# A change to a kernel

A Trainium2 kernel in raw Bass. Each change is traced through the code before it is run; then its result is given, and at the end why.

## The inputs

From the reference program:

~~~python
kernel_name = 'mk_rec_standalone_d1_rec_r8_6c65bb'
~~~

The reference program's inputs, by name, type and shape:

~~~text
r_dense_x: float32 [512, 13]
r_cat_idx: int32 [512, 26]
L0_rec_emb_table: float32 [26, 12500, 128]
L0_rec_Wd1: float32 [13, 512]
L0_rec_bd1: float32 [512]
L0_rec_Wd2: float32 [512, 256]
L0_rec_bd2: float32 [256]
L0_rec_Wdf: float32 [256, 128]
L0_rec_bdf: float32 [128]
L0_rec_Wt1: float32 [479, 1024]
L0_rec_bt1: float32 [1024]
L0_rec_Wt2: float32 [1024, 1024]
L0_rec_bt2: float32 [1024]
L0_rec_Wt3: float32 [1024, 512]
L0_rec_bt3: float32 [512]
L0_rec_Wt4: float32 [512, 256]
L0_rec_bt4: float32 [256]
L0_rec_Wo: float32 [256, 1]
L0_rec_bo: float32 [1]
~~~

## The kernel

This version passes the check below.

~~~python
import concourse.bass as bass
from concourse import mybir
from contextlib import ExitStack
F32 = mybir.dt.float32
F32R = mybir.dt.float32r
I32 = mybir.dt.int32
U32 = mybir.dt.uint32
ALU = mybir.AluOpType
ACT = mybir.ActivationFunctionType
P = 128
N_CAT, N_CONT, E, VOCAB = 26, 13, 128, 12500
BATCH = 512
TILES = BATCH // P
BOT = [N_CONT, 512, 256, E]
NZ = N_CAT + 1
HALF = NZ // 2
PAIRS = NZ * HALF
PAIR_CHUNKS = 3
IC = NZ // PAIR_CHUNKS
PC = IC * HALF
TOP = [PAIRS + E, 1024, 1024, 512, 256]
M1, M2, M3 = (n // P for n in TOP[1:4])
HALF2 = TOP[2] // 2
Q = 4
GROUPS = P // Q
SQ = 32
SETS = 4
SET = P // SETS
BF = P // SET
SET_BLOCKS = 6
BLOCKS = N_CAT
SET_COLUMNS = TILES * SETS * SET_BLOCKS
GROUP_BLOCKS = [4, 3, 4, 2] * 2
NG = len(GROUP_BLOCKS)
GROUP_FROM = [sum(GROUP_BLOCKS[:g]) for g in range(NG)]
ACT_ZT, DVE_ZT = 5, 6
RING = 38
PRODUCTS_2, PRODUCTS_3 = 6 * M1, 3 * M2
FEATURES_1 = [{1: [0], 4: [1]}, {0: [0], 2: [1]}, {0: [0], 1: [1]}, {}]
FEATURES_2 = [{0: [2], 8: [3], 22: [4], 36: [5]}, {0: [2], 4: [3], 20: [4], 32: [5]}, {0: [2], 2: [3], 14: [4], 26: [5], 44: [6]}, {}]
FEATURES_3 = [{2: [6], 10: [7]}, {0: [6], 6: [7]}, {2: [7]}, {}]
GRAMS_1 = [{7: 0}, {5: 0}, {5: 0}, {}]
GRAMS_2 = [{14: 1, 42: 2}, {10: 1, 40: 2}, {8: 1, 34: 2}, {}]
GRAMS_3 = [{16: 3}, {12: 3}, {8: 3}, {}]
PAIRS_AT = [PRODUCTS_3, PRODUCTS_3, 22, None]
TURN_3_AT, LAYER_4_AT = 1, 4
TURN_2 = PRODUCTS_2 // 2 + 6
TURN_2B = 6
SPLIT_LOADS = M1 + M2 // 2
COLS = {}
_at = 0
for _name, _n in (("bd1", 4), ("bd2", 2), ("bdf", 1), ("bt1", M1), ("bo", 1)):
    COLS[_name] = _at
    _at += _n
N_SMALL = _at
ROW2, ROW3, ROW4, ROWO = 0, TOP[2], TOP[2] + TOP[3], TOP[2] + TOP[3] + TOP[4]
N_ROWS = ROWO + TOP[4]
def block_column(t, i):
    u, i = divmod(BLOCKS * t + i, BLOCKS // 2)
    if i == SET_BLOCKS:
        return SET_COLUMNS + u
    return 2 * SET_BLOCKS * u + (i if i < SET_BLOCKS else i - 1)
def group_of(i):
    return max(g for g in range(NG) if GROUP_FROM[g] <= i)
def at_least(engine, sem, n):
    if n > 0:
        engine.wait_ge(sem, n)
def build(nc, x_t, cat_idx, emb, small, rows_in, wd1, wd2, wdf, wt1, wt2, wt3, wt4, out):
    ctx = ExitStack()
    with ctx:
        def sb(name, shape, dt=F32, where=ctx):
            return where.enter_context(nc.sbuf_tensor(name, shape, dt))
        def pb(name, shape, dt=F32):
            return ctx.enter_context(nc.psum_tensor(name, shape, dt))
        def sem(name):
            return ctx.enter_context(nc.semaphore(name))
        w1 = sb("w1", [P, PAIR_CHUNKS, TOP[1]])
        w2h = sb("w2h", [P, M1, TOP[2]], F32R)
        w3h = sb("w3h", [P, M2, TOP[3]], F32R)
        with ExitStack() as whole:
            w2 = sb("w2", [P, M1, TOP[2]], where=whole)
            w3 = sb("w3", [P, M2, TOP[3]], where=whole)
        w2l = sb("w2l", [P, M1, TOP[2]], F32R)
        w3l = sb("w3l", [P, M2, TOP[3]], F32R)
        w4 = sb("w4", [P, M3, TOP[4]])
        sm = sb("sm", [P, N_SMALL])
        bc = sb("bc", [P, N_ROWS])
        rows = sb("rows", [P, RING, E])
        zt = sb("zt", [P, GROUPS, Q, 32])
        xb = sb("xb", [P, NZ + HALF, SQ])
        xp = sb("xp", [P, NZ, HALF])
        raw = sb("raw", [P, 2, HALF2])
        xt = sb("xt", [P, PAIR_CHUNKS, P])
        dense_t = sb("dense_t", [P, BATCH])
        pre = sb("pre", [P, TILES, M1, P])
        ident = sb("ident", [P, P])
        row_of = sb("row_of", [P, TILES * BLOCKS], I32)
        act = sb("act", [P, 2, HALF2])
        a3 = sb("a3", [P, M3, P])
        z4 = sb("z4", [P, 2, TOP[4]])
        logits = sb("logits", [P, P])
        probs = sb("probs", [TILES, P])
        table_warm = sb("table_warm", [P, 1])
        with ExitStack() as start:
            w1d = sb("w1d", [P, TOP[1]], where=start)
            wd2_sb = sb("wd2_sb", [P, 4, BOT[2]], where=start)
            wdf_sb = sb("wdf_sb", [P, 2, BOT[3]], where=start)
            idx = sb("idx", [P, TILES * BLOCKS], I32, where=start)
            idx_clip = sb("idx_clip", [P, TILES * BLOCKS], I32, where=start)
            idx_neg = sb("idx_neg", [P, TILES * BLOCKS], I32, where=start)
            bias_row = sb("bias_row", [1, N_ROWS], where=start)
            ones = sb("ones", [1, P], where=start)
            base = sb("base", [P, TILES * BLOCKS], I32, where=start)
            step = sb("step", [P, SET_COLUMNS], I32, where=start)
            quarter = sb("quarter", [P, 1], where=start)
        a1h = sb("a1h", [P, M1, P], F32R)
        a1l = sb("a1l", [P, M1, P], F32R)
        a2h = sb("a2h", [P, M2, P], F32R)
        a2l = sb("a2l", [P, M2, P], F32R)
        xc = act[:, 0, :][0:N_CONT, :]
        wd1_sb = a3[:].rearrange("p a b -> p (a b)")[0:N_CONT, :]
        flat_pre = pre[:].rearrange("p t m b -> p (t m b)")
        h1 = flat_pre[:, 0:4 * BATCH].rearrange("p (m b) -> p m b", m=4)
        h2 = flat_pre[:, 4 * BATCH:6 * BATCH].rearrange("p (m b) -> p m b", m=2)
        tp = pb("tp", [P, 2, 512])
        gp = pb("gp", [P, 4, 512])
        mp = pb("mp", [P, 2, 512])
        idx_in = sem("idx_in")
        bottom_in = sem("bottom_in")
        small_in = sem("small_in")
        wd2_in = sem("wd2_in")
        w1d_in = sem("w1d_in")
        w1_in = [sem(f"w1_in{c}") for c in range(PAIR_CHUNKS)]
        w4_in = sem("w4_in")
        rows_sem = sem("rows_sem")
        row_ready = sem("row_ready")
        bc_made = sem("bc_made")
        w_in = [sem(f"w_in{n}") for n in range(SPLIT_LOADS)]
        step_made = sem("step_made")
        base_made = sem("base_made")
        ident_made = sem("ident_made")
        zeroed = sem("zeroed")
        idx_step = sem("idx_step")
        gathered = [[sem(f"gathered{p}_{g}") for g in range(NG)] for p in range(2)]
        bot_ready = sem("bot_ready")
        bot_out = sem("bot_out")
        pre_ready = sem("pre_ready")
        pre_out = sem("pre_out")
        w_hi = sem("w_hi")
        w_lo = sem("w_lo")
        ft_ready = sem("ft_ready")
        zt_act = sem("zt_act")
        zt_dve = sem("zt_dve")
        gram_ready = sem("gram_ready")
        xb_ready = sem("xb_ready")
        xp_act = sem("xp_act")
        xp_dve = sem("xp_dve")
        pairs_ready = sem("pairs_ready")
        xt_ready = sem("xt_ready")
        l1_ready = sem("l1_ready")
        l1_out = sem("l1_out")
        a1_hi = sem("a1_hi")
        a1_lo = sem("a1_lo")
        l2_ready = sem("l2_ready")
        a2_hi = sem("a2_hi")
        a2_lo = sem("a2_lo")
        l3_ready = sem("l3_ready")
        raw_ready = sem("raw_ready")
        turned = sem("turned")
        a3_ready = sem("a3_ready")
        l4_ready = sem("l4_ready")
        z4_ready = sem("z4_ready")
        logits_ready = sem("logits_ready")
        logits_turned = sem("logits_turned")
        probs_ready = sem("probs_ready")
        out_done = sem("out_done")
        def bias(name, m):
            return sm[:, COLS[name] + m:COLS[name] + m + 1]
        def grams_by_column(n):
            return gp[:, 0:2, :].rearrange("p k (g j) -> p j (k g)", j=SQ)[:, 0:n, :]
        def pairs_of(i0, n):
            flat = xb[:].rearrange("p a b -> p (a b)")
            return bass.AP(tensor=flat.tensor, offset=flat.offset + (SQ + 1) * i0 + SQ, ap=[list(flat.ap[0]), [SQ + 1, n], [SQ, HALF]])
        def zt_features(j, f0, f1):
            return zt[:].rearrange("p g q f -> p (g q) f")[:, SET * j:SET * (j + 1), f0:f1]
        def transposed(g, n0, nf):
            return gp[:, 2 + g % 2, n0 * SET:(n0 + nf) * SET].rearrange("p (f r) -> p r f", f=nf)
        def turned_bank(t, h):
            if h < 2:
                return tp[:, h, :]
            if t == TILES - 1:
                return tp[:, 0, :] if h == 2 else gp[:, 0, :]
            return gp[:, 0, :]
        def split_weights(n):
            if n < M1:
                return [w[:, n, :] for w in (w2, w2h, w2l)]
            k = 2 * (n - M1)
            return [w[:, k:k + 2, :].rearrange("p k n -> p (k n)") for w in (w3, w3h, w3l)]
        block = ctx.enter_context(nc.Block())
        @block.sync
        def _(sp):
            sp.dma_start(idx[:], cat_idx).then_inc(idx_in, 16)
            sp.dma_start(wd1_sb[:], wd1).then_inc(bottom_in, 16)
            sp.dma_start(xc[:], x_t).then_inc(bottom_in, 16)
            sp.dma_start(sm[:], small).then_inc(small_in, 16)
            sp.dma_start(wd2_sb[:], wd2.rearrange("(k p) n -> p k n", p=P)).then_inc(wd2_in, 16)
            sp.wait_ge(idx_step, 4)
            sp.dma_start(wdf_sb[:], wdf.rearrange("(k p) n -> p k n", p=P)).then_inc(wd2_in, 16)
            def load_to_split(n):
                dst = split_weights(n)[0]
                if n < M1:
                    src = wt2[n * P:(n + 1) * P, :]
                else:
                    k = 2 * (n - M1)
                    src = wt3[k * P:(k + 2) * P, :].rearrange("(k p) n -> p k n", p=P)
                    dst = dst.rearrange("p (k n) -> p k n", k=2)
                sp.dma_start(dst, src).then_inc(w_in[n], 16)
            load_to_split(0)
            sp.dma_start(w1d[:], wt1[PAIRS:PAIRS + E, :]).then_inc(w1d_in, 16)
            for n in range(1, M1):
                if n >= 3:
                    sp.wait_ge(w_in[n - 2], 16)
                load_to_split(n)
            for c in range(PAIR_CHUNKS):
                if c == 0:
                    sp.wait_ge(w_in[M1 - 1], 16)
                else:
                    sp.wait_ge(w1_in[c - 1], 16)
                sp.dma_start(w1[0:PC, c, :], wt1[c * PC:(c + 1) * PC, :]).then_inc(w1_in[c], 16)
            sp.wait_ge(w1_in[2], 16)
            sp.dma_start(bias_row[:], rows_in).then_inc(rows_sem, 16)
            sp.wait_ge(gathered[0][NG - 1], 16 * GROUP_BLOCKS[NG - 1])
            for n in range(M1, SPLIT_LOADS):
                if n > M1:
                    sp.wait_ge(w_in[n - 1], 16)
                load_to_split(n)
            sp.wait_ge(w_in[SPLIT_LOADS - 1], 16)
            sp.dma_start(w4[:], wt4.rearrange("(k p) n -> p k n", p=P)).then_inc(w4_in, 16)
            sp.wait_ge(probs_ready, 1)
            sp.dma_start(out.rearrange("(t p) c -> t (p c)", p=P), probs[:]).then_inc(out_done, 16)
            sp.wait_ge(out_done, 16)
        @block.gpsimd
        def _(pool):
            pool.iota(step[:], pattern=[[0, SETS * TILES], [VOCAB, SET_BLOCKS]], base=0, channel_multiplier=0).then_inc(step_made, 1)
            pool.memset(ident[:], 0.0).then_inc(ident_made, 1)
            pool.wait_ge(ident_made, 1)
            pool.affine_select(out=ident[:], in_=ident[:], compare_op=ALU.not_equal, fill=1.0, base=0,
                               pattern=[[-1, P]], channel_multiplier=1).then_inc(ident_made, 1)
            pool.wait_ge(idx_step, 4)
            for t in range(TILES):
                for i in range(BLOCKS):
                    n = BLOCKS * t + i
                    if n >= RING:
                        before, was = divmod(n - RING, BLOCKS)
                        pool.wait_ge(ft_ready, NG * before + group_of(was) + 1)
                    c = block_column(t, i)
                    pool.indirect_dma_start(
                        out=rows[:, n % RING, :], out_offset=None, in_=emb.rearrange("c v e -> (c v) e"),
                        in_offset=bass.IndirectOffsetOnAxis(ap=row_of[:, c:c + 1].bitcast(U32), axis=0),
                    ).then_inc(gathered[t % 2][group_of(i)], 16)
        @block.tensor
        def _(pe):
            def bottom():
                pe.wait_ge(bottom_in, 32)
                n = 0
                for m in range(4):
                    at_least(pe, bot_out, n - 1)
                    pe.matmul(mp[:, n % 2, :], wd1_sb[:, m * P:(m + 1) * P], xc[:], start=True, stop=True).then_inc(bot_ready, 1)
                    n += 1
                pe.wait_ge(wd2_in, 32)
                for m in range(2):
                    at_least(pe, bot_out, n - 1)
                    for k in range(4):
                        if m == 0:
                            pe.wait_ge(bot_out, k + 1)
                        last = pe.matmul(mp[:, n % 2, :], wd2_sb[:, k, m * P:(m + 1) * P], h1[:, k, :], start=(k == 0), stop=(k == 3))
                    last.then_inc(bot_ready, 1)
                    n += 1
                for k in range(2):
                    pe.wait_ge(bot_out, 4 + k + 1)
                    last = pe.matmul(mp[:, n % 2, :], wdf_sb[:, k, :], h2[:, k, :], start=(k == 0), stop=(k == 1))
                last.then_inc(bot_ready, 1)
            def dense_products(m):
                if m == 0:
                    pe.wait_ge(bot_out, 7)
                elif m >= 2:
                    pe.wait_ge(pre_out, m - 1)
                pe.matmul(mp[:, (m + 1) % 2, :], w1d[:, m * P:(m + 1) * P], dense_t[:], start=True, stop=True).then_inc(pre_ready, 1)
            def transpose_features(t, g):
                i0, nb = GROUP_FROM[g], GROUP_BLOCKS[g]
                pe.wait_ge(gathered[t % 2][g], 16 * nb * (t // 2 + 1))
                if g == 2:
                    pe.wait_ge(zt_act, ACT_ZT * t + 1)
                elif g == 3:
                    pe.wait_ge(zt_dve, DVE_ZT * t + 2)
                elif g == 4:
                    pe.wait_ge(zt_act, ACT_ZT * t + 3)
                elif g == 5:
                    pe.wait_ge(zt_dve, DVE_ZT * t + 3)
                elif g == 6:
                    pe.wait_ge(zt_act, ACT_ZT * t + 4)
                elif g == 7:
                    pe.wait_ge(zt_dve, DVE_ZT * t + 5)
                for n in range(nb):
                    last = pe.transpose(gp[:, 2 + g % 2, n * P:(n + 1) * P], rows[:, (BLOCKS * t + i0 + n) % RING, :], ident[:])
                last.then_inc(ft_ready, 1)
            def grams(t, j):
                pe.wait_ge(zt_act, ACT_ZT * t + (2, 3, 4, 5)[j])
                pe.wait_ge(zt_dve, DVE_ZT * t + (1, 3, 4, 6)[j])
                for g in range(GROUPS // SETS * j, GROUPS // SETS * (j + 1)):
                    for q in range(Q):
                        c = SQ * (g % 16)
                        last = pe.matmul(gp[SQ * q:SQ * (q + 1), g // 16, c:c + NZ], zt[:, g, q, :], zt[:, g, q, 0:NZ], start=True, stop=True)
                if j == SETS - 1:
                    last.then_inc(gram_ready, 1)
            def bias_rows(c):
                if c == 0:
                    pe.wait_ge(rows_sem, 16)
                    pe.wait_ge(zeroed, 3)
                elif c >= 2:
                    pe.wait_ge(bc_made, c - 1)
                pe.matmul(tp[:, c % 2, :], ones[:], bias_row[:, c * 512:(c + 1) * 512], start=True, stop=True).then_inc(row_ready, 1)
            def transpose_pairs(t):
                for c in range(PAIR_CHUNKS):
                    if c == 0:
                        pe.wait_ge(xp_act, t + 1)
                        pe.wait_ge(xb_ready, 2 * (t + 1))
                    if c == 1:
                        pe.wait_ge(xp_dve, t + 1)
                    src = xp[:, IC * c:IC * (c + 1), :].rearrange("p i d -> p (i d)")
                    last = pe.transpose(gp[0:PC, 1, c * P:(c + 1) * P], src, ident[:])
                last.then_inc(pairs_ready, 1)
            def layer_1(t):
                for m in range(M1):
                    for g in FEATURES_1[t].get(m, ()):
                        transpose_features(t + 1, g)
                    if m in GRAMS_1[t]:
                        grams(t + 1, GRAMS_1[t][m])
                    if m == 0:
                        pe.wait_ge(xt_ready, t + 1)
                    for k in range(PAIR_CHUNKS):
                        last = pe.matmul(tp[:, m // 4, (m % 4) * P:(m % 4 + 1) * P], w1[0:PC, k, m * P:(m + 1) * P], xt[0:PC, k, :],
                                         start=(k == 0), stop=(k == PAIR_CHUNKS - 1))
                    if m % 4 == 3:
                        last.then_inc(l1_ready, 1)
                    if t >= 1 and m == TURN_3_AT:
                        turn(t - 1, 2)
                    if t >= 1 and m == LAYER_4_AT:
                        layer_4(t - 1)
            def turn(t, h):
                pe.wait_ge(raw_ready, 3 * t + h + 1)
                for c in range(4):
                    last = pe.transpose(turned_bank(t, h)[:, c * P:(c + 1) * P], raw[:, h % 2, c * P:(c + 1) * P], ident[:])
                last.then_inc(turned, 1)
            def layer_2(t):
                if t == 0:
                    pe.wait_ge(w_lo, M1)
                for n in range(PRODUCTS_2):
                    for g in FEATURES_2[t].get(n, ()):
                        transpose_features(t + 1, g)
                    if n in GRAMS_2[t]:
                        grams(t + 1, GRAMS_2[t][n])
                    if n == PRODUCTS_2 // 2:
                        at_least(pe, z4_ready, t)
                    if n == TURN_2:
                        turn(t, 0)
                    h, k, part = n // (3 * M1), n % (3 * M1) // 3, n % 3
                    cols = slice(h * HALF2, (h + 1) * HALF2)
                    if h == 0 and k % 4 == 0 and part == 0:
                        pe.wait_ge(a1_hi, 2 * t + k // 4 + 1)
                    if h == 0 and k % 4 == 0 and part == 2:
                        pe.wait_ge(a1_lo, 2 * t + k // 4 + 1)
                    a, w = ((a1h, w2h), (a1h, w2l), (a1l, w2h))[part]
                    last = pe.matmul(mp[:, h, :], a[:, k, :], w[:, k, cols], start=(k == 0 and part == 0), stop=(k == M1 - 1 and part == 2))
                    if k == M1 - 1 and part == 2:
                        last.then_inc(l2_ready, 1)
            def layer_3(t):
                if t == 0:
                    pe.wait_ge(w_lo, SPLIT_LOADS)
                for n in range(PRODUCTS_3):
                    for g in FEATURES_3[t].get(n, ()):
                        transpose_features(t + 1, g)
                    if n in GRAMS_3[t]:
                        grams(t + 1, GRAMS_3[t][n])
                    if n == PAIRS_AT[t]:
                        transpose_pairs(t + 1)
                    if n == TURN_2B:
                        turn(t, 1)
                    k, part = n // 3, n % 3
                    if k % 4 == 0 and part == 0:
                        pe.wait_ge(a2_hi, 2 * t + k // 4 + 1)
                    if k % 4 == 0 and part == 2:
                        pe.wait_ge(a2_lo, 2 * t + k // 4 + 1)
                    a, w = ((a2h, w3h), (a2h, w3l), (a2l, w3h))[part]
                    last = pe.matmul(mp[:, 0, :], a[:, k, :], w[:, k, :], start=(n == 0), stop=(n == PRODUCTS_3 - 1))
                last.then_inc(l3_ready, 1)
            def layer_4(t):
                if t == 0:
                    pe.wait_ge(w4_in, 16)
                for k in range(M3):
                    if t < TILES - 1 and k == 0:
                        pe.wait_ge(a3_ready, t + 1)
                    if t == TILES - 1 and k % 2 == 0:
                        pe.wait_ge(a3_ready, t + 1 + k // 2)
                    last = pe.matmul(mp[:, 1, 0:TOP[4]], a3[:, k, :], w4[:, k, :], start=(k == 0), stop=(k == M3 - 1))
                last.then_inc(l4_ready, 1)
            bottom()
            pe.wait_ge(ident_made, 2)
            transpose_features(0, 0)
            transpose_features(0, 1)
            pe.wait_ge(w1d_in, 16)
            for m in range(2):
                dense_products(m)
            grams(0, 0)
            for m in range(2, 4):
                dense_products(m)
            transpose_features(0, 2)
            for m in range(4, M1):
                dense_products(m)
            transpose_features(0, 3)
            grams(0, 1)
            transpose_features(0, 4)
            transpose_features(0, 5)
            grams(0, 2)
            transpose_features(0, 6)
            for c in range(4):
                bias_rows(c)
            transpose_features(0, 7)
            grams(0, 3)
            transpose_pairs(0)
            for c in range(PAIR_CHUNKS):
                pe.wait_ge(w1_in[c], 16)
            pe.wait_ge(pre_out, M1)
            pe.wait_ge(bc_made, 4)
            for t in range(TILES - 1):
                layer_1(t)
                layer_2(t)
                layer_3(t)
                if PAIRS_AT[t] == PRODUCTS_3:
                    transpose_pairs(t + 1)
            t = TILES - 1
            layer_1(t)
            layer_2(t)
            layer_3(t)
            for h in range(2):
                pe.wait_ge(raw_ready, 3 * t + 2 + h + 1)
                for c in range(2):
                    last = pe.transpose(turned_bank(t, 2 + h)[:, c * P:(c + 1) * P], raw[:, 0, (2 * h + c) * P:(2 * h + c + 1) * P], ident[:])
                last.then_inc(turned, 1)
            layer_4(t)
            pe.wait_ge(logits_ready, TILES)
            pe.transpose(mp[:, 0, 0:P], logits[:], ident[:]).then_inc(logits_turned, 1)
        @block.scalar
        def _(sc):
            def split_hi(n):
                weights, high, _ = split_weights(n)
                sc.wait_ge(w_in[n], 16)
                sc.copy(high, weights).then_inc(w_hi, 1)
            def bottom_out(n):
                name, m, dst = (("bd1", n, h1[:, n, :]) if n < 4 else ("bd2", n - 4, h2[:, n - 4, :]) if n < 6 else ("bdf", 0, dense_t[:]))
                sc.wait_ge(bot_ready, n + 1)
                sc.activation(dst, mp[:, n % 2, :], ACT.Relu, bias=bias(name, m)).then_inc(bot_out, 1)
            def dense_products_out(m):
                sc.wait_ge(pre_ready, m + 1)
                sc.activation(pre[:, :, m, :], mp[:, (m + 1) % 2, :].rearrange("p (t b) -> p t b", t=TILES), ACT.Identity,
                              bias=bias("bt1", m)).then_inc(pre_out, 1)
            def features(t, g):
                sc.wait_ge(ft_ready, NG * t + g + 1)
                sc.copy(zt_features(g // 2, 0, 16), transposed(g, 0, 16)).then_inc(zt_act, 1)
                if g == 0:
                    if t == 0:
                        sc.wait_ge(bot_out, 7)
                    sc.copy(zt[:, :, :, N_CAT].rearrange("p g q -> p q g"),
                            dense_t[:, t * P:(t + 1) * P].rearrange("p (q g) -> p q g", q=Q)).then_inc(zt_act, 1)
            def pairs_out(t):
                sc.wait_ge(xb_ready, 2 * t + 1)
                sc.copy(xp[:, 0:NZ - HALF, :], pairs_of(0, NZ - HALF)).then_inc(xp_act, 1)
                sc.wait_ge(pairs_ready, t + 1)
                sc.copy(xt[0:PC, :, :].rearrange("p c b -> p (c b)"), gp[0:PC, 1, 0:PAIR_CHUNKS * P]).then_inc(xt_ready, 1)
            def layer_1_hi(t, h):
                sc.wait_ge(l1_out, 2 * t + h + 1)
                sc.activation(a1h[:, 4 * h:4 * h + 4, :].rearrange("p m b -> p (m b)"), act[:, h, :], ACT.Relu).then_inc(a1_hi, 1)
            def layer_2_hi(t, h):
                sc.wait_ge(turned, 3 * t + h + 1)
                sc.activation(a2h[:, 4 * h:4 * h + 4, :].rearrange("p m b -> p (m b)"), tp[:, h, :], ACT.Relu).then_inc(a2_hi, 1)
            def relu_3(t):
                sc.wait_ge(turned, 3 * t + 3)
                sc.activation(a3[:].rearrange("p m b -> p (m b)"), turned_bank(t, 2), ACT.Relu).then_inc(a3_ready, 1)
            def sigmoid():
                sc.wait_ge(logits_turned, 1)
                sc.activation(probs[:], mp[0:TILES, 0, 0:P], ACT.Sigmoid, bias=sm[0:TILES, COLS["bo"]:COLS["bo"] + 1]).then_inc(probs_ready, 1)
            sc.wait_ge(ident_made, 2)
            sc.activation(table_warm[:], ident[:, 0:1], ACT.Sigmoid)
            sc.wait_ge(small_in, 16)
            for n in range(4):
                bottom_out(n)
            split_hi(0)
            split_hi(1)
            bottom_out(4)
            split_hi(2)
            split_hi(3)
            bottom_out(5)
            split_hi(4)
            bottom_out(6)
            sc.wait_ge(zeroed, 2)
            features(0, 0)
            for m in range(4):
                dense_products_out(m)
            features(0, 2)
            for m in range(4, M1):
                dense_products_out(m)
                if m % 2:
                    split_hi(5 + m // 2 - 2)
            features(0, 4)
            split_hi(7)
            features(0, 6)
            pairs_out(0)
            for n in range(M1, SPLIT_LOADS):
                split_hi(n)
            for t in range(TILES - 1):
                for m in range(M1):
                    for g in FEATURES_1[t].get(m, ()):
                        if g % 2 == 0:
                            features(t + 1, g)
                    if t >= 1 and m == TURN_3_AT + 1:
                        relu_3(t - 1)
                    if m == M1 - 3:
                        layer_1_hi(t, 0)
                layer_1_hi(t, 1)
                for n in range(PRODUCTS_2):
                    for g in FEATURES_2[t].get(n, ()):
                        if g % 2 == 0:
                            features(t + 1, g)
                    if n == TURN_2:
                        layer_2_hi(t, 0)
                for n in range(PRODUCTS_3):
                    for g in FEATURES_3[t].get(n, ()):
                        if g % 2 == 0:
                            features(t + 1, g)
                    if n == TURN_2B:
                        layer_2_hi(t, 1)
                pairs_out(t + 1)
            t = TILES - 1
            relu_3(t - 1)
            layer_1_hi(t, 0)
            layer_1_hi(t, 1)
            layer_2_hi(t, 0)
            layer_2_hi(t, 1)
            for h in range(2):
                sc.wait_ge(turned, 3 * t + 2 + h + 1)
                sc.activation(a3[:, 2 * h:2 * h + 2, :].rearrange("p m b -> p (m b)"), turned_bank(t, 2 + h)[:, 0:2 * P], ACT.Relu).then_inc(a3_ready, 1)
            sigmoid()
        @block.vector
        def _(ve):
            for k in range(BF):
                ve.memset(quarter[SET * k:SET * (k + 1), :], float(k * VOCAB)).then_inc(base_made, 1)
                ve.memset(base[SET * k:SET * (k + 1), SET_COLUMNS:], (BF * SET_BLOCKS + k % 2) * VOCAB).then_inc(base_made, 1)
            ve.wait_ge(step_made, 1)
            ve.wait_ge(base_made, 2 * BF)
            ve.tensor_scalar(base[:, 0:SET_COLUMNS], step[:], float(BF), quarter[:], ALU.mult, ALU.add).then_inc(base_made, 1)
            ve.wait_ge(idx_in, 16)
            ve.tensor_scalar(idx_clip[:], idx[:], float(-VOCAB), float(VOCAB - 1), ALU.max, ALU.min).then_inc(idx_step, 1)
            ve.wait_ge(idx_step, 1)
            ve.tensor_scalar(idx_neg[:], idx_clip[:], 0.0, float(VOCAB), ALU.is_lt, ALU.mult).then_inc(idx_step, 1)
            ve.wait_ge(idx_step, 2)
            ve.tensor_tensor(idx[:], idx_clip[:], idx_neg[:], ALU.add).then_inc(idx_step, 1)
            ve.wait_ge(idx_step, 3)
            ve.wait_ge(base_made, 2 * BF + 1)
            ve.tensor_tensor(row_of[:], idx[:], base[:], ALU.add).then_inc(idx_step, 1)
            ve.memset(zt[:, :, :, NZ:SQ], 0.0).then_inc(zeroed, 1)
            ve.memset(logits[:], 0.0).then_inc(zeroed, 1)
            ve.memset(ones[:], 1.0).then_inc(zeroed, 1)
            def split_lo(n):
                weights, high, low = split_weights(n)
                ve.wait_ge(w_hi, n + 1)
                ve.tensor_tensor(low, weights, high.bitcast(F32), ALU.subtract).then_inc(w_lo, 1)
            def features(t, g):
                ve.wait_ge(ft_ready, NG * t + g + 1)
                if g % 4 == 1:
                    ve.tensor_copy(zt_features(g // 2, 16, N_CAT), transposed(g, 0, 10)).then_inc(zt_dve, 1)
                    ve.tensor_copy(zt_features(g // 2 + 1, 24, N_CAT), transposed(g, 10, 2)).then_inc(zt_dve, 1)
                else:
                    ve.tensor_copy(zt_features(g // 2, 16, 24), transposed(g, 0, 8)).then_inc(zt_dve, 1)
            def bias_rows_out(c):
                ve.wait_ge(row_ready, c + 1)
                ve.tensor_copy(bc[:, c * 512:(c + 1) * 512], tp[:, c % 2, :]).then_inc(bc_made, 1)
            def turn_sums(t):
                ve.wait_ge(gram_ready, t + 1)
                for x, n in ((xb[:, 0:NZ, :], NZ), (xb[:, NZ:NZ + HALF, :], HALF)):
                    ve.transpose(x, grams_by_column(n)).then_inc(xb_ready, 1)
                ve.wait_ge(xb_ready, 2 * (t + 1))
                ve.tensor_copy(xp[:, NZ - HALF:NZ, :], pairs_of(NZ - HALF, HALF)).then_inc(xp_dve, 1)
            def layer_1_sum(t, h):
                ve.wait_ge(l1_ready, 2 * t + h + 1)
                ve.tensor_tensor(act[:, h, :], tp[:, h, :], pre[:, t, 4 * h:4 * h + 4, :].rearrange("p m b -> p (m b)"), ALU.add).then_inc(l1_out, 1)
            def layer_1_lo(t, h):
                ve.wait_ge(a1_hi, 2 * t + h + 1)
                ve.scalar_tensor_tensor(out=a1l[:, 4 * h:4 * h + 4, :].rearrange("p m b -> p (m b)"), in0=act[:, h, :], scalar=0.0,
                                        in1=a1h[:, 4 * h:4 * h + 4, :].rearrange("p m b -> p (m b)").bitcast(F32),
                                        op0=ALU.max, op1=ALU.subtract).then_inc(a1_lo, 1)
            def layer_2_sum(t, h):
                ve.wait_ge(l2_ready, 2 * t + h + 1)
                ve.tensor_tensor(raw[:, h, :], mp[:, h, :], bc[:, ROW2 + h * HALF2:ROW2 + (h + 1) * HALF2], ALU.add).then_inc(raw_ready, 1)
            def layer_2_lo(t, h):
                ve.wait_ge(a2_hi, 2 * t + h + 1)
                ve.scalar_tensor_tensor(out=a2l[:, 4 * h:4 * h + 4, :].rearrange("p m b -> p (m b)"), in0=tp[:, h, :], scalar=0.0,
                                        in1=a2h[:, 4 * h:4 * h + 4, :].rearrange("p m b -> p (m b)").bitcast(F32),
                                        op0=ALU.max, op1=ALU.subtract).then_inc(a2_lo, 1)
            def layer_3_sum(t):
                ve.wait_ge(l3_ready, t + 1)
                ve.tensor_tensor(raw[:, 0, :], mp[:, 0, :], bc[:, ROW3:ROW3 + TOP[3]], ALU.add).then_inc(raw_ready, 1)
            def last_layers(t):
                ve.wait_ge(l4_ready, t + 1)
                ve.tensor_tensor(z4[:, 0, :], mp[:, 1, 0:TOP[4]], bc[:, ROW4:ROW4 + TOP[4]], ALU.add).then_inc(z4_ready, 1)
                ve.wait_ge(z4_ready, t + 1)
                ve.scalar_tensor_tensor(out=z4[:, 1, :], in0=z4[:, 0, :], scalar=0.0, in1=bc[:, ROWO:ROWO + TOP[4]], op0=ALU.max,
                                        op1=ALU.mult, accum_out=logits[:, t:t + 1]).then_inc(logits_ready, 1)
            for n in range(5):
                split_lo(n)
            features(0, 1)
            for n in range(5, 7):
                split_lo(n)
            features(0, 3)
            features(0, 5)
            split_lo(7)
            for c in range(4):
                bias_rows_out(c)
            features(0, 7)
            turn_sums(0)
            for n in range(M1, SPLIT_LOADS):
                split_lo(n)
            ve.wait_ge(bc_made, 4)
            for t in range(TILES - 1):
                for m in range(M1):
                    for g in FEATURES_1[t].get(m, ()):
                        if g % 2:
                            features(t + 1, g)
                    if m == M1 // 2:
                        layer_1_sum(t, 0)
                    if m == M1 - 2:
                        layer_1_lo(t, 0)
                    if t >= 1 and m == M1 - 1:
                        last_layers(t - 1)
                layer_1_sum(t, 1)
                layer_1_lo(t, 1)
                for n in range(PRODUCTS_2):
                    if n == PRODUCTS_2 // 2:
                        layer_2_sum(t, 0)
                    for g in FEATURES_2[t].get(n, ()):
                        if g % 2:
                            features(t + 1, g)
                    if n == TURN_2:
                        layer_2_lo(t, 0)
                layer_2_sum(t, 1)
                for n in range(PRODUCTS_3):
                    for g in FEATURES_3[t].get(n, ()):
                        if g % 2:
                            features(t + 1, g)
                    if n == TURN_2B:
                        layer_2_lo(t, 1)
                turn_sums(t + 1)
                layer_3_sum(t)
            t = TILES - 1
            layer_1_sum(t, 0)
            layer_1_lo(t, 0)
            last_layers(t - 1)
            layer_1_sum(t, 1)
            layer_1_lo(t, 1)
            for h in range(2):
                layer_2_sum(t, h)
                layer_2_lo(t, h)
            ve.wait_ge(l3_ready, t + 1)
            for h in range(2):
                ve.tensor_tensor(raw[:, 0, 2 * h * P:2 * (h + 1) * P], mp[:, 0, 2 * h * P:2 * (h + 1) * P],
                                 bc[:, ROW3 + 2 * h * P:ROW3 + 2 * (h + 1) * P], ALU.add).then_inc(raw_ready, 1)
            last_layers(t)
def pair_rows():
    rows = []
    for i in range(NZ):
        for d in range(1, HALF + 1):
            lo, hi = sorted((i, (i + d) % NZ))
            rows.append(lo * (2 * NZ - lo - 1) // 2 + hi - lo - 1)
    return rows
def kernel(**inputs):
    import numpy as np
    import concourse.bacc as bacc
    from concourse.bass_utils import run_bass_kernel_spmd as run
    a = {k.replace("L0_rec_", ""): np.asarray(v) for k, v in inputs.items()}
    small = np.concatenate([np.broadcast_to(a[n], (P, 1)) if n == "bo" else a[n].reshape(-1, P).T for n in COLS], axis=1)
    order = pair_rows() + list(range(PAIRS, PAIRS + E))
    by_set = a["r_cat_idx"].reshape(TILES, Q, SETS, GROUPS // SETS, N_CAT).transpose(0, 2, 3, 1, 4).reshape(TILES, SETS, SET, N_CAT)
    blocks = by_set[..., :BF * SET_BLOCKS].reshape(TILES, SETS, SET, SET_BLOCKS, BF).transpose(4, 2, 0, 1, 3).reshape(P, -1)
    shared = by_set[..., BF * SET_BLOCKS:].reshape(2 * TILES, 2, SET, 2).transpose(1, 3, 2, 0).reshape(P, -1)
    laid_out = {
        "x_t": a["r_dense_x"].T, "cat_idx": np.concatenate([blocks, shared], axis=1), "emb": a["emb_table"], "small": small,
        "rows": np.concatenate([a[n].reshape(1, -1) for n in ("bt2", "bt3", "bt4", "Wo")], axis=1), "wd1": a["Wd1"], "wd2": a["Wd2"], "wdf": a["Wdf"],
        "wt1": a["Wt1"][order], "wt2": a["Wt2"], "wt3": a["Wt3"], "wt4": a["Wt4"],
    }
    nc = bacc.Bacc("TRN2", target_bir_lowering=False, num_devices=1, dynamic_dma_scratch_size=8192)
    arrays, args = {}, []
    for name, x in laid_out.items():
        x = np.ascontiguousarray(x)
        arrays[f"in_{name}"] = x
        args.append(nc.dram_tensor(f"in_{name}", x.shape, mybir.dt.from_np(x.dtype), kind="ExternalInput").ap())
    args.append(nc.dram_tensor("out_0", (BATCH, 1), F32, kind="ExternalOutput").ap())
    build(nc, *args)
    r = run(nc, [arrays], core_ids=[0])
    return r.results[0]["out_0"]
~~~

## The check

Each version is built for the chip and then run in the instruction-level simulator with its race detector on. The run must end, and the outputs must be finite and agree with the reference within bounds. A version can fail by a data race, a semaphore race, a deadlock, NaN or inf, wrong values, a read of memory that it has not written, or a refusal by the build. The simulator fills memory that was never written with NaN and refuses most reads of bytes that still belong to an earlier tile.

## Change 1, to the kernel above

~~~diff
--- before.py
+++ after.py
@@ -36,13 +36,14 @@
 ACT_ZT, DVE_ZT = 5, 6
 RING = 38
 PRODUCTS_2, PRODUCTS_3 = 6 * M1, 3 * M2
-FEATURES_1 = [{1: [0], 4: [1]}, {0: [0], 2: [1]}, {0: [0], 1: [1]}, {}]
-FEATURES_2 = [{0: [2], 8: [3], 22: [4], 36: [5]}, {0: [2], 4: [3], 20: [4], 32: [5]}, {0: [2], 2: [3], 14: [4], 26: [5], 44: [6]}, {}]
-FEATURES_3 = [{2: [6], 10: [7]}, {0: [6], 6: [7]}, {2: [7]}, {}]
-GRAMS_1 = [{7: 0}, {5: 0}, {5: 0}, {}]
-GRAMS_2 = [{14: 1, 42: 2}, {10: 1, 40: 2}, {8: 1, 34: 2}, {}]
-GRAMS_3 = [{16: 3}, {12: 3}, {8: 3}, {}]
-PAIRS_AT = [PRODUCTS_3, PRODUCTS_3, 22, None]
+FEATURES_1 = [{2: [0], 6: [1]}, {0: [0], 2: [1]}, {0: [0], 2: [1]}, {}]
+FEATURES_2 = [{6: [2], 18: [3], 36: [4]}, {0: [2], 8: [3], 22: [4], 38: [5]}, {2: [2], 10: [3], 26: [4], 40: [5]}, {}]
+FEATURES_3 = [{0: [5], 14: [6], 20: [7]}, {2: [6], 12: [7]}, {8: [6], 16: [7]}, {}]
+GRAMS_1 = [{}, {5: 0}, {6: 0}, {}]
+GRAMS_2 = [{2: 0, 26: 1}, {14: 1, 44: 2}, {16: 1, 46: 2}, {}]
+GRAMS_3 = [{6: 2, 23: 3}, {18: 3}, {22: 3}, {}]
+PAIRS_AT = [PRODUCTS_3, PRODUCTS_3, PRODUCTS_3, None]
+FIRST_COLUMNS = 2 * SET_BLOCKS
 TURN_3_AT, LAYER_4_AT = 1, 4
 TURN_2 = PRODUCTS_2 // 2 + 6
 TURN_2B = 6
@@ -108,8 +109,6 @@
             idx = sb("idx", [P, TILES * BLOCKS], I32, where=start)
             idx_clip = sb("idx_clip", [P, TILES * BLOCKS], I32, where=start)
             idx_neg = sb("idx_neg", [P, TILES * BLOCKS], I32, where=start)
-            bias_row = sb("bias_row", [1, N_ROWS], where=start)
-            ones = sb("ones", [1, P], where=start)
             base = sb("base", [P, TILES * BLOCKS], I32, where=start)
             step = sb("step", [P, SET_COLUMNS], I32, where=start)
             quarter = sb("quarter", [P, 1], where=start)
@@ -133,8 +132,7 @@
         w1_in = [sem(f"w1_in{c}") for c in range(PAIR_CHUNKS)]
         w4_in = sem("w4_in")
         rows_sem = sem("rows_sem")
-        row_ready = sem("row_ready")
-        bc_made = sem("bc_made")
+        w_mid = sem("w_mid")
         w_in = [sem(f"w_in{n}") for n in range(SPLIT_LOADS)]
         step_made = sem("step_made")
         base_made = sem("base_made")
@@ -227,12 +225,13 @@
                 else:
                     sp.wait_ge(w1_in[c - 1], 16)
                 sp.dma_start(w1[0:PC, c, :], wt1[c * PC:(c + 1) * PC, :]).then_inc(w1_in[c], 16)
-            sp.wait_ge(w1_in[2], 16)
-            sp.dma_start(bias_row[:], rows_in).then_inc(rows_sem, 16)
             sp.wait_ge(gathered[0][NG - 1], 16 * GROUP_BLOCKS[NG - 1])
+            sp.dma_start(bc[:], bass.AP(tensor=rows_in.tensor, offset=rows_in.offset, ap=[[0, P], [1, N_ROWS]])).then_inc(rows_sem, 16)
             for n in range(M1, SPLIT_LOADS):
-                if n > M1:
-                    sp.wait_ge(w_in[n - 1], 16)
+                if n == M1 + 1:
+                    sp.wait_ge(rows_sem, 16)
+                elif n > M1 + 1:
+                    sp.wait_ge(w_in[n - 2], 16)
                 load_to_split(n)
             sp.wait_ge(w_in[SPLIT_LOADS - 1], 16)
             sp.dma_start(w4[:], wt4.rearrange("(k p) n -> p k n", p=P)).then_inc(w4_in, 16)
@@ -253,6 +252,8 @@
                     if n >= RING:
                         before, was = divmod(n - RING, BLOCKS)
                         pool.wait_ge(ft_ready, NG * before + group_of(was) + 1)
+                    if t == 0 and i == SET_BLOCKS:
+                        pool.wait_ge(idx_step, 8)
                     c = block_column(t, i)
                     pool.indirect_dma_start(
                         out=rows[:, n % RING, :], out_offset=None, in_=emb.rearrange("c v e -> (c v) e"),
@@ -313,13 +314,6 @@
                         last = pe.matmul(gp[SQ * q:SQ * (q + 1), g // 16, c:c + NZ], zt[:, g, q, :], zt[:, g, q, 0:NZ], start=True, stop=True)
                 if j == SETS - 1:
                     last.then_inc(gram_ready, 1)
-            def bias_rows(c):
-                if c == 0:
-                    pe.wait_ge(rows_sem, 16)
-                    pe.wait_ge(zeroed, 3)
-                elif c >= 2:
-                    pe.wait_ge(bc_made, c - 1)
-                pe.matmul(tp[:, c % 2, :], ones[:], bias_row[:, c * 512:(c + 1) * 512], start=True, stop=True).then_inc(row_ready, 1)
             def transpose_pairs(t):
                 for c in range(PAIR_CHUNKS):
                     if c == 0:
@@ -338,6 +332,8 @@
                         grams(t + 1, GRAMS_1[t][m])
                     if m == 0:
                         pe.wait_ge(xt_ready, t + 1)
+                        if t == 0:
+                            pe.wait_ge(w_lo, M1)
                     for k in range(PAIR_CHUNKS):
                         last = pe.matmul(tp[:, m // 4, (m % 4) * P:(m % 4 + 1) * P], w1[0:PC, k, m * P:(m + 1) * P], xt[0:PC, k, :],
                                          start=(k == 0), stop=(k == PAIR_CHUNKS - 1))
@@ -354,7 +350,7 @@
                 last.then_inc(turned, 1)
             def layer_2(t):
                 if t == 0:
-                    pe.wait_ge(w_lo, M1)
+                    pe.wait_ge(pre_out, M1)
                 for n in range(PRODUCTS_2):
                     for g in FEATURES_2[t].get(n, ()):
                         transpose_features(t + 1, g)
@@ -411,27 +407,25 @@
             pe.wait_ge(w1d_in, 16)
             for m in range(2):
                 dense_products(m)
+            transpose_features(0, 2)
             grams(0, 0)
-            for m in range(2, 4):
-                dense_products(m)
-            transpose_features(0, 2)
-            for m in range(4, M1):
-                dense_products(m)
             transpose_features(0, 3)
+            dense_products(2)
             grams(0, 1)
             transpose_features(0, 4)
+            for m in range(3, 5):
+                dense_products(m)
             transpose_features(0, 5)
+            dense_products(5)
             grams(0, 2)
+            dense_products(6)
             transpose_features(0, 6)
-            for c in range(4):
-                bias_rows(c)
             transpose_features(0, 7)
             grams(0, 3)
+            dense_products(7)
             transpose_pairs(0)
             for c in range(PAIR_CHUNKS):
                 pe.wait_ge(w1_in[c], 16)
-            pe.wait_ge(pre_out, M1)
-            pe.wait_ge(bc_made, 4)
             for t in range(TILES - 1):
                 layer_1(t)
                 layer_2(t)
@@ -456,6 +450,9 @@
                 weights, high, _ = split_weights(n)
                 sc.wait_ge(w_in[n], 16)
                 sc.copy(high, weights).then_inc(w_hi, 1)
+                if n < M1:
+                    at_least(sc, w_lo, n)
+                    sc.copy(tp[:].rearrange("p k n -> p (k n)").bitcast(F32R), weights).then_inc(w_mid, 1)
             def bottom_out(n):
                 name, m, dst = (("bd1", n, h1[:, n, :]) if n < 4 else ("bd2", n - 4, h2[:, n - 4, :]) if n < 6 else ("bdf", 0, dense_t[:]))
                 sc.wait_ge(bot_ready, n + 1)
@@ -498,25 +495,28 @@
             split_hi(1)
             bottom_out(4)
             split_hi(2)
-            split_hi(3)
             bottom_out(5)
-            split_hi(4)
             bottom_out(6)
             sc.wait_ge(zeroed, 2)
             features(0, 0)
-            for m in range(4):
+            for m in range(2):
                 dense_products_out(m)
             features(0, 2)
-            for m in range(4, M1):
-                dense_products_out(m)
-                if m % 2:
-                    split_hi(5 + m // 2 - 2)
+            dense_products_out(2)
+            split_hi(3)
             features(0, 4)
+            dense_products_out(3)
+            dense_products_out(4)
+            split_hi(4)
+            dense_products_out(5)
+            dense_products_out(6)
+            split_hi(5)
+            features(0, 6)
+            split_hi(6)
+            dense_products_out(7)
+            pairs_out(0)
             split_hi(7)
-            features(0, 6)
-            pairs_out(0)
-            for n in range(M1, SPLIT_LOADS):
-                split_hi(n)
+            split_hi(8)
             for t in range(TILES - 1):
                 for m in range(M1):
                     for g in FEATURES_1[t].get(m, ()):
@@ -527,12 +527,17 @@
                     if m == M1 - 3:
                         layer_1_hi(t, 0)
                 layer_1_hi(t, 1)
+                if t == 0:
+                    split_hi(9)
+                    split_hi(10)
                 for n in range(PRODUCTS_2):
                     for g in FEATURES_2[t].get(n, ()):
                         if g % 2 == 0:
                             features(t + 1, g)
                     if n == TURN_2:
                         layer_2_hi(t, 0)
+                        if t == 0:
+                            split_hi(11)
                 for n in range(PRODUCTS_3):
                     for g in FEATURES_3[t].get(n, ()):
                         if g % 2 == 0:
@@ -559,21 +564,24 @@
             ve.wait_ge(base_made, 2 * BF)
             ve.tensor_scalar(base[:, 0:SET_COLUMNS], step[:], float(BF), quarter[:], ALU.mult, ALU.add).then_inc(base_made, 1)
             ve.wait_ge(idx_in, 16)
-            ve.tensor_scalar(idx_clip[:], idx[:], float(-VOCAB), float(VOCAB - 1), ALU.max, ALU.min).then_inc(idx_step, 1)
-            ve.wait_ge(idx_step, 1)
-            ve.tensor_scalar(idx_neg[:], idx_clip[:], 0.0, float(VOCAB), ALU.is_lt, ALU.mult).then_inc(idx_step, 1)
-            ve.wait_ge(idx_step, 2)
-            ve.tensor_tensor(idx[:], idx_clip[:], idx_neg[:], ALU.add).then_inc(idx_step, 1)
-            ve.wait_ge(idx_step, 3)
             ve.wait_ge(base_made, 2 * BF + 1)
-            ve.tensor_tensor(row_of[:], idx[:], base[:], ALU.add).then_inc(idx_step, 1)
+            for n, cols in enumerate((slice(0, FIRST_COLUMNS), slice(FIRST_COLUMNS, TILES * BLOCKS))):
+                ve.tensor_scalar(idx_clip[:, cols], idx[:, cols], float(-VOCAB), float(VOCAB - 1), ALU.max, ALU.min).then_inc(idx_step, 1)
+                ve.wait_ge(idx_step, 4 * n + 1)
+                ve.tensor_scalar(idx_neg[:, cols], idx_clip[:, cols], 0.0, float(VOCAB), ALU.is_lt, ALU.mult).then_inc(idx_step, 1)
+                ve.tensor_tensor(idx[:, cols], idx_clip[:, cols], base[:, cols], ALU.add).then_inc(idx_step, 1)
+                ve.wait_ge(idx_step, 4 * n + 3)
+                ve.tensor_tensor(row_of[:, cols], idx[:, cols], idx_neg[:, cols], ALU.add).then_inc(idx_step, 1)
             ve.memset(zt[:, :, :, NZ:SQ], 0.0).then_inc(zeroed, 1)
             ve.memset(logits[:], 0.0).then_inc(zeroed, 1)
-            ve.memset(ones[:], 1.0).then_inc(zeroed, 1)
             def split_lo(n):
                 weights, high, low = split_weights(n)
-                ve.wait_ge(w_hi, n + 1)
-                ve.tensor_tensor(low, weights, high.bitcast(F32), ALU.subtract).then_inc(w_lo, 1)
+                if n < M1:
+                    ve.wait_ge(w_mid, n + 1)
+                    ve.tensor_tensor(low, weights, tp[:].rearrange("p k n -> p (k n)"), ALU.subtract).then_inc(w_lo, 1)
+                else:
+                    ve.wait_ge(w_hi, n + 1)
+                    ve.tensor_tensor(low, weights, high.bitcast(F32), ALU.subtract).then_inc(w_lo, 1)
             def features(t, g):
                 ve.wait_ge(ft_ready, NG * t + g + 1)
                 if g % 4 == 1:
@@ -581,9 +589,6 @@
                     ve.tensor_copy(zt_features(g // 2 + 1, 24, N_CAT), transposed(g, 10, 2)).then_inc(zt_dve, 1)
                 else:
                     ve.tensor_copy(zt_features(g // 2, 16, 24), transposed(g, 0, 8)).then_inc(zt_dve, 1)
-            def bias_rows_out(c):
-                ve.wait_ge(row_ready, c + 1)
-                ve.tensor_copy(bc[:, c * 512:(c + 1) * 512], tp[:, c % 2, :]).then_inc(bc_made, 1)
             def turn_sums(t):
                 ve.wait_ge(gram_ready, t + 1)
                 for x, n in ((xb[:, 0:NZ, :], NZ), (xb[:, NZ:NZ + HALF, :], HALF)):
@@ -615,21 +620,18 @@
                 ve.wait_ge(z4_ready, t + 1)
                 ve.scalar_tensor_tensor(out=z4[:, 1, :], in0=z4[:, 0, :], scalar=0.0, in1=bc[:, ROWO:ROWO + TOP[4]], op0=ALU.max,
                                         op1=ALU.mult, accum_out=logits[:, t:t + 1]).then_inc(logits_ready, 1)
-            for n in range(5):
+            for n in range(3):
                 split_lo(n)
             features(0, 1)
-            for n in range(5, 7):
-                split_lo(n)
             features(0, 3)
+            split_lo(3)
             features(0, 5)
-            split_lo(7)
-            for c in range(4):
-                bias_rows_out(c)
+            split_lo(4)
+            split_lo(5)
             features(0, 7)
             turn_sums(0)
-            for n in range(M1, SPLIT_LOADS):
+            for n in range(6, 9):
                 split_lo(n)
-            ve.wait_ge(bc_made, 4)
             for t in range(TILES - 1):
                 for m in range(M1):
                     for g in FEATURES_1[t].get(m, ()):
@@ -643,6 +645,10 @@
                         last_layers(t - 1)
                 layer_1_sum(t, 1)
                 layer_1_lo(t, 1)
+                if t == 0:
+                    split_lo(9)
+                    split_lo(10)
+                    ve.wait_ge(rows_sem, 16)
                 for n in range(PRODUCTS_2):
                     if n == PRODUCTS_2 // 2:
                         layer_2_sum(t, 0)
@@ -651,6 +657,8 @@
                             features(t + 1, g)
                     if n == TURN_2:
                         layer_2_lo(t, 0)
+                        if t == 0:
+                            split_lo(11)
                 layer_2_sum(t, 1)
                 for n in range(PRODUCTS_3):
                     for g in FEATURES_3[t].get(n, ()):
~~~

### Trace

1. Hunks in order.
 - Schedule tables: FEATURES, GRAMS and PAIRS_AT are new, and FIRST_COLUMNS = 12 is added.
 - `start` scope: `bias_row` and `ones` are gone.
 - Semaphores: `row_ready` and `bc_made` are replaced by `w_mid`.
 - sync: `bc` is loaded by a broadcast DMA, with new waits between the w3 loads.
 - gpsimd: a wait of `idx_step` 8 at t=0, i=6.
 - tensor: `bias_rows` is removed, `w_lo` 8 moves ahead of layer 1, `pre_out` 8 moves ahead of layer 2, and the prologue is reordered.
 - scalar: a second copy goes into both banks of `tp`, and the order changes.
 - vector: index work in two column parts, `split_lo` reads `tp`, reordered, and a wait on `rows_sem`.

2. Index parts. For n=0, op1 writes clip and increments to 1. Op2 and op3 follow the wait of 1, and op4 waits for 3, which covers both `idx_neg` and the in-place `idx`. For n=1 the numbers are 5, 7, 8. Base needs 2*4+1 = 9, which is waited. Pool starts at 4 and uses `block_column(0, 0..5)` = 0..5, inside columns 0..11. At i=6 the column is 96, from the second part, and the wait of 8 stands there. Sums stay under 26*12500 = 325000, exact in fp32, and addition order is immaterial.

3. Overlays. `w2l` takes w2's bytes, so `low` is written in place. Is every reader of `weights` finished first? Both ACT copies precede it: the second carries `w_mid`, and `ve.wait_ge(w_mid, n + 1)` waits on it. The first copy is older on the ACT queue, which the Trainium skill's PSUM page gives as strict FIFO, with increments firing on completion. DVE then reads and writes the same fp32 elements in a two-source op at 1x, so no second half runs ahead.

4. The `start` bytes: w1d 4096, wd2 4096, wdf 1024, three index buffers 1248, base 416, step 384, quarter 4, making 11268. The later tensors a1h, a1l, a2h, a2l take 16384. The high-water mark therefore falls from about 19972 to 16384. Base, step and quarter now lie under a2h. The first a2h write follows `turned`, and behind it are PE, gathers, Pool's wait of `idx_step` 8, and DVE's last index op. That closes it.

5. `tp` as scratch. `weights` is [128,1024] fp32, exactly two banks. The ACT output is 4-byte float32r in PSUM, legal for ScalarE; DVE has one PSUM input and one SBUF input. Copy n waits `at_least(sc, w_lo, n)`: n=1 needs lo(0), n=7 needs lo(6). PE's first use of `tp` is now layer 1, m=0, behind `pe.wait_ge(w_lo, M1)`. FEATURES_1[0] has nothing at m=0, and bias_rows no longer writes there. No overlap of ACT, DVE and PE in these banks is found. The residual is weights minus the same float32r rounding as before.

6. Prologue deadlock, by hand. ACT hi(1), hi(2) need lo(0), lo(1), and DVE runs lo 0..2 first. PE tf2 needs zt_act 1; grams0 needs 2 and zt_dve 1; tf3 needs zt_dve 2. dp2 needs pre_out 1. grams1 needs zt_act 3 and zt_dve 3, both supplied before hi(3) and lo(3). dp3 and dp4 need pre_out 2 and 3, given before hi(3). dp5 needs 4, from dpo3 after f4, whose tf4 is already issued. hi(4) needs lo(3); hi(5) needs lo(4), after f5, whose tf5 precedes dp5. dp6 needs pre_out 5. f6 needs tf6, which needs zt_act 4. DVE lo(5) needs w_mid 6 from hi(5), then f7. hi(6) needs w_lo 6, which is lo(5). dp7 needs pre_out 6. turn_sums(0) precedes lo(6); pairs_out(0) needs xb_ready and pairs_ready. hi(7) needs lo(6) with w_mid 7 already there. Every wait has a supplier ahead of it.

7. Removed wait before layer 1: who protects `pre` for `layer_1_sum(0, 0)`, which waits only on `l1_ready`? PE's m=0 waits `xt_ready` 1, incremented by an ACT copy issued after `dense_products_out(7)`. FIFO completion carries pre_out 8 with it; DVE also passed `w_mid` 8. Layer 1 at t=0 never writes `mp`, and layer 2 waits pre_out 8 before reusing bank 0. PE's w2h reads are covered through w_mid 8 and w_lo 8.

8. `bc`. The DMA has a [0,128],[1,2048] source and a [128,2048] destination, same bytes as the old ones-matmul. The first reader is layer_2_sum(0,0), after `ve.wait_ge(rows_sem, 16)`; later readers are also DVE. w_in[9] issues after rows_sem, w_in[10] after w_in[8], w_in[11] after w_in[9]; each has its own semaphore. SP's gathered[0][7] wait of 32 still precedes this, and ACT's hi(8) needs only w_in[8].

9. `zeroed` now ends at 2. ACT waits for 2 before f0; grams(0,0) waits zt_act 2, which orders the zt pad memset. `ones` has no reader left.

10. Table t=0. Features run 0,1 / 2,3,4 / 5,6,7 in order. grams(1,0) at n=2 needs zt_act 7 and zt_dve 7, ready from layer 1. grams1 at 26 follows tf3 at 18; DVE does f3 before sum at 24. hi(11)/lo(11) stand after TURN_2 = 30: turn(0,0) needs raw_ready 1 from l2_ready at n=23, so a2_hi arrives, and w_lo 12 is met before layer 3. In layer 3, tf5 at 0, grams2 at 6 ahead of the turn (DVE f5 is ahead of lo), tf6 at 14, tf7 at 20, grams3 at 23, which is the last index of 24.

11. Table t=1, 2. Does grams0 overwrite gp bank 0 while relu_3 reads it? It runs at m=5 and m=6; layer_4 at the end of m=4 waits a3_ready. That order holds. tf5 at 38/40 and grams2 at 44/46 agree with DVE's place after lo at 30. grams3 at 18/22 follows tf7 at 12/16. At t=2, PAIRS_AT = 24 takes the branch after layer_3, so pairs for tile 3 are still made; they follow gram_ready and xb_ready as at t=0.

12. Forecast: no fault is found. The riskiest new access is ACT's write into both `tp` banks, closed by `at_least(sc, w_lo, n)` and `pe.wait_ge(w_lo, M1)`. Next is the now indirect order of `pre`, closed by `pe.wait_ge(xt_ready, t + 1)` and the ACT FIFO. The version is expected to pass.

Verdict before the run: it passes the check (chance of passing: 85 in 100).

### Result

The version passed the check.

## Why change 1 passed

A near version deadlocked:

~~~text
DeadlockException: Deadlock detected!
simulate(): machine quiescent with 29 timeline(s) still parked — deadlock:
  core 0 I-1841: parked on SemWait { wait: SyncWait { sync_type: semaphore, id: 154, ant_name: Some("xb_ready"), wait_mode: sem_ge_imm, wait_value: Some(3), wait_reg: None }, receive_overhead_ns: 8 }
  core 0 I-2002: parked on SemWait { wait: SyncWait { sync_type: semaphore, id: 153, ant_name: Some("gram_ready"), wait_mode: sem_ge_imm, wait_value: Some(2), wait_reg: None }, receive_overhead_ns: 7 }
[cut]
~~~

From that version to this one:

~~~diff
--- before.py
+++ after.py
@@ -42,5 +42,5 @@
 GRAMS_1 = [{}, {5: 0}, {6: 0}, {}]
 GRAMS_2 = [{2: 0, 26: 1}, {14: 1, 44: 2}, {16: 1, 46: 2}, {}]
-GRAMS_3 = [{6: 2}, {18: 3}, {22: 3}, {}]
+GRAMS_3 = [{6: 2, 23: 3}, {18: 3}, {22: 3}, {}]
 PAIRS_AT = [PRODUCTS_3, PRODUCTS_3, PRODUCTS_3, None]
 FIRST_COLUMNS = 2 * SET_BLOCKS
~~~

The schedule tables are the easiest place to break. For tile 1, `grams` must be issued for all four sets, and only set 3, through `if j == SETS - 1:` and `last.then_inc(gram_ready, 1)`, raises `gram_ready`. In this version sets 0 and 1 come from `{2: 0, 26: 1}`, and sets 2 and 3 from `{6: 2, 23: 3}`. PRODUCTS_3 is 3 * 8 = 24, so n = 23 is the last trip and is reached. It follows group 7 at n = 20 and precedes `transpose_pairs(t + 1)`.

The near version had `{6: 2}`, so set 3 of tile 1 was never issued. `turn_sums(1)` then waits on `gram_ready` for 1 + 1 = 2, the value in the message for I-2002. Its two increments of `xb_ready` never come, so `pairs_out(1)` stays at `2 * t + 1` = 3, the value for I-1841. The instruction-to-line match is likely, from name and value. The rule comes from the code: a wait needs an increment that some trip really issues.

The new scratch in `tp` is closed apart from this by `at_least(sc, w_lo, n)` on ScalarE and `pe.wait_ge(w_lo, M1)` ahead of layer 1. The pass settles this for the simulator only; a chip run is not run.

The trace in hindsight. The forecast was right. Step 10 decided the case: it places `grams3 at 23, which is the last index of 24`, the entry that the near version lacks. It does not spell out that this entry alone brings `gram_ready` to 2 for tile 1. Steps 5 and 6 close the `tp` scratch and the reordered prologue. Recounted and correct: 11268, 19972 and 16384 bytes in step 4, column 96 in step 2, `zt_act` 7 and `zt_dve` 7 in step 10. The trace left no doubt open for the result to settle, and no step rested on left-out lines.

To carry over. When schedule tables are rewritten, check for each tile that every set appears exactly once at an index the loop reaches. Do this first for the set whose last instruction carries the only increment another engine waits for.
